# A change to a kernel

A Trainium2 kernel in raw Bass. Each change is traced through the code before it is run; then its result is given, and at the end why.

## The inputs

From the reference program:

~~~python
kernel_name = 'mk_pixart_seq_d4_seqx_r8_919e9a'
~~~

The reference program's inputs, by name, type and shape:

~~~text
x: float32 [8, 256, 128]
cond_1024: float32 [8, 128]
ctx_768: float32 [8, 1601, 96]
L0_xcond_ln1_w: float32 [128]
L0_xcond_ln1_b: float32 [128]
L0_xcond_g1_w: float32 [128, 128]
L0_xcond_g1_b: float32 [128]
L0_xcond_b1_w: float32 [128, 128]
L0_xcond_b1_b: float32 [128]
L0_xcond_ln2_w: float32 [128]
L0_xcond_ln2_b: float32 [128]
L0_xcond_g2_w: float32 [128, 128]
L0_xcond_g2_b: float32 [128]
L0_xcond_b2_w: float32 [128, 128]
L0_xcond_b2_b: float32 [128]
L0_xcond_sa_wq: float32 [128, 1024]
L0_xcond_sa_wkv: float32 [128, 2048]
L0_xcond_sa_wo: float32 [1024, 128]
L0_xcond_sa_bo: float32 [128]
L0_xcond_ca_lnc_w: float32 [96]
L0_xcond_ca_lnc_b: float32 [96]
L0_xcond_ca_wq: float32 [128, 1024]
L0_xcond_ca_wkv: float32 [96, 2048]
L0_xcond_ca_wo: float32 [1024, 128]
L0_xcond_ca_bo: float32 [128]
L0_xcond_ff_w1: float32 [128, 512]
L0_xcond_ff_b1: float32 [512]
L0_xcond_ff_w2: float32 [512, 128]
L0_xcond_ff_b2: float32 [128]
L1_xcond_W_ada: float32 [128, 768]
L1_xcond_b_ada: float32 [768]
L1_xcond_W_qkv: float32 [128, 384]
L1_xcond_b_qkv: float32 [384]
L1_xcond_W_proj: float32 [128, 128]
L1_xcond_b_proj: float32 [128]
L1_xcond_W_ctx: float32 [96, 128]
L1_xcond_b_ctx: float32 [128]
L1_xcond_W_q: float32 [128, 128]
L1_xcond_W_k: float32 [128, 128]
L1_xcond_W_v: float32 [128, 128]
L1_xcond_W_out: float32 [128, 128]
L1_xcond_b_out: float32 [128]
L1_xcond_W_fc1: float32 [128, 512]
L1_xcond_b_fc1: float32 [512]
L1_xcond_W_fc2: float32 [512, 128]
L1_xcond_b_fc2: float32 [128]
L2_xcond_n1_w: float32 [128, 256]
L2_xcond_n1_b: float32 [256]
L2_xcond_n2_w: float32 [128, 256]
L2_xcond_n2_b: float32 [256]
L2_xcond_n3_w: float32 [128, 256]
L2_xcond_n3_b: float32 [256]
L2_xcond_q1: float32 [128, 1024]
L2_xcond_k1: float32 [128, 1024]
L2_xcond_v1: float32 [128, 1024]
L2_xcond_o1_w: float32 [1024, 128]
L2_xcond_o1_b: float32 [128]
L2_xcond_q2: float32 [128, 1024]
L2_xcond_k2: float32 [96, 1024]
L2_xcond_v2: float32 [96, 1024]
L2_xcond_o2_w: float32 [1024, 128]
L2_xcond_o2_b: float32 [128]
L2_xcond_ff_w1: float32 [128, 1024]
L2_xcond_ff_b1: float32 [1024]
L2_xcond_ff_w2: float32 [512, 128]
L2_xcond_ff_b2: float32 [128]
L3_xcond_adaln_w: float32 [1152, 128]
L3_xcond_adaln_b: float32 [1152]
L3_xcond_qn_w: float32 [8]
L3_xcond_qn_b: float32 [8]
L3_xcond_kn_w: float32 [8]
L3_xcond_kn_b: float32 [8]
L3_xcond_ca_in_w: float32 [384, 128]
L3_xcond_ca_in_b: float32 [384]
L3_xcond_ca_out_w: float32 [128, 128]
L3_xcond_ca_out_b: float32 [128]
L3_xcond_cond_w: float32 [128, 96]
L3_xcond_cond_b: float32 [128]
L3_xcond_w1: float32 [512, 128]
L3_xcond_w3: float32 [512, 128]
L3_xcond_w2: float32 [128, 512]
~~~

## The kernel

This version passes the check below. Parts that the changes do not touch are left out, as marked.

~~~python
from contextlib import ExitStack
from dataclasses import dataclass
import concourse.bass as bass
from concourse import mybir
F32 = mybir.dt.float32
BF16 = mybir.dt.bfloat16
F16 = mybir.dt.float16
ALU = mybir.AluOpType
ACT = mybir.ActivationFunctionType
AX = mybir.AxisListType
P = 128
B, N, D = 8, 256, 128
M, DC = 1601, 96
H = 16
QT = N // P
CT = -(-M // P)
LAST = M - (CT - 1) * P
# ... lines 18 to 24 stand in the diff
    def __init__(self, sub, wide, cross, rope=False, src=None, time=0.0):
        self.sub, self.wide, self.cross, self.rope, self.src, self.time = sub, wide, cross, rope, src, time
        self.heads = 2 if wide else 4
        self.units = H // self.heads
        self.keys = M if cross else N
# ... lines 30 to 36 stand in the diff
        cuts = [-(-self.keys * i // pieces) for i in range(pieces + 1)]
        self.kc = [(a, b - a) for a, b in zip(cuts, cuts[1:])]
        self.ops = 1 + len(self.kc)
        per = 4 if cross or not wide else 2
        self.vjobs = [(t, min(per, self.kt - t)) for t in range(0, self.kt, per)]
        self.jobs = self.wide_jobs() if wide else self.narrow_jobs()
        kinds = [kind for kind, _, _ in self.jobs]
        self.shift_job = kinds.index("shift")
        self.last_max = len(kinds) - 1 - kinds[::-1].index("max")
        if wide:
            self.last_op = len(kinds) - 1 - kinds[::-1].index("op")
            self.last_low = len(kinds) - 1 - kinds[::-1].index("low")
            self.first_val = kinds.index("val")
            self.last_val = len(kinds) - 1 - kinds[::-1].index("val")
            self.sum_job = kinds.index("sum")
    def wide_jobs(self):
# ... lines 53 to 64 left out
        return out + [("shift", 0, 0)] + vals[2:] + end
    def narrow_jobs(self):
        if not self.cross:
            return [("max", (h, None), 0) for h in range(4)] + [("shift", 0, 0)]
        out = [("max", (h, q), k) for g in (0, 2) for q in range(QT) for k in range(len(self.kc)) for h in (g, g + 1)]
        return out + [("shift", 0, 0)]
    def rows(self, t):
# ... lines 72 to 77 stand in the diff
        6: Attention(6, True, False, time=7.0), 7: Attention(7, True, True, time=26.0)}
NARROW = {3: Attention(3, False, False, time=6.0), 4: Attention(4, False, True, src=0, time=21.0),
          9: Attention(9, False, False, time=6.0), 10: Attention(10, False, True, src=1, time=21.0)}
ATT = {**WIDE, **NARROW}
# ... lines 82 to 85 left out
BEFORE = {s: ATTS[i - 1] for i, s in enumerate([*sorted(ATT), END]) if i}
def prelude(s):
    if s == 0:
        return [("load", 0, 0), ("stats", 0, 0), ("ln", 0, 0)]
    out = []
    t, before = ATT.get(s), BEFORE[s]
    if not before.wide:
        out += [("turn", s, q) for q in range(QT)] + [("back", s, 0)]
    out.append(("project", s, 0))
    if s == 1:
        out += [("ctx", s, j) for j in range(8)] + [("gate", s, 0)]
    if t and t.src is not None:
        out += [("src", s, j) for j in range(len(t.kc))] + [("keys", s, j) for j in range(len(t.kc))]
        out += [("val", s, j) for j in range(len(t.vjobs))]
    if s - 1 in FFN:
        hidden = 2 if FFN[s - 1] < 2 else 4
        out += [("stats", s - 1, 0), ("ln", s - 1, 0)] + [("ff", s - 1, j) for j in range(hidden)] + [("ffout", s - 1, 0)]
    if s == END:
        return out
    out += [("stats", s, 0), ("ln", s, 0)]
    if s == 9:
        out += [("hn", s, 0), ("hn", s, 1)]
    if t.src is None and not t.wide:
        out += [("keys", s, 0)]
    if not t.wide:
        out += [("queries", s, 0)]
    if t.src is None and not t.wide:
        out += [("val", s, 0)]
    return out
QUIET = ("load", "stats", "low")
def takes_bank(kind):
    return kind not in QUIET
# ... lines 118 to 126 left out
def make_units():
    out, chunk, wide_at, narrow_at = [], 0, 0, 0
# ... lines 129 to 137 left out
UNITS = make_units()
# ... lines 139 to 154 left out
def make_order():
    out = []
    begins, ends, expanded, values_at, scores_at, scored, done = {}, {}, {}, {}, {}, {}, {}
# ... lines 158 to 160 left out
    def place_prelude(s, u, begin):
        nonlocal free
        at = free
# ... lines 164 to 167 left out
        for m in order:
# ... lines 169 to 171 left out
            if kind in ("turn", "project"):
                at = max(at, ends[BEFORE[s].sub, u])
            if kind == "keys" and ATT[s].cross and u % 2:
                at = max(at, expanded[s, u - 1] + 3.0)
            at += {("ctx", 4): 6.0, ("hn", 1): 5.0, ("ffout", 0): 2.5}.get((kind, j), 0.0)
            put(at, "pre", s, u, m)
            at += AFTER[kind] + (5.0 if kind == "project" and BEFORE[s].wide else 0.0)
        free = begins[s, u] = at
    def place_scores(un):
        for c in range(un.t.chunks):
            g = un.chunk + c
            if g < SLOTS:
# ... lines 184 to 191 stand in the diff
                if un.n and un.p == 0:
                    at = max(at, begins[un.t.sub, un.u] + (4.0 if un.t.wide else 9.0))
# ... lines 194 to 201 stand in the diff
        floor = scored[n - 2] + 0.001 if n >= 2 else -100.0 + 20.0 * n
        if un.p == 0:
            floor = max(floor, begins[t.sub, un.u])
        kinds = [kind for kind, _, _ in t.jobs]
        if not t.wide:
            before = [one for one in UNITS[:n] if not one.t.wide][-NK_SLOTS:]
            expand = begins[t.sub, un.u]
            if len(before) == NK_SLOTS:
                expand = max(expand, scored[before[0].n] + 0.001)
# ... lines 211 to 239 left out
        for j, kind in enumerate(kinds):
# ... lines 241 to 259 left out
    for un in UNITS:
# ... lines 261 to 268 left out
        for pair in range(t.pairs):
# ... lines 270 to 279 left out
def of_kind(s, kind):
    return [m for m, (k, _, _) in enumerate(prelude(s)) if k == kind]
def last_of(s, u):
    return LAST_UNIT[s, u]
def op_job(t, i):
    return t.jobs.index(("op", i, 1 if t.rope else 0))
def holds(one):
    if one[0] == "pre":
        kind, sub, j = prelude(one[1])[one[3]]
        on_act = kind in ("ctx", "src", "val", "back") or kind == "ff" and (FFN[sub] < 2 or j % 2 == 0)
        return "ACT" if on_act else "DVE", one
    t, j = UNITS[one[1]].t, one[2]
    kind, i, k = t.jobs[j]
# ... lines 293 to 298 stand in the diff
        self.wide = [un for un in UNITS if un.t.wide]
        self.narrow = [un for un in UNITS if not un.t.wide]
        for time, i, one in static:
            place = {"pre": self.pre, "job": self.job, "scores": self.scores, "values": self.values,
                     "close": self.close, "scale": self.scale, "copy": self.copy, "expand": self.expand,
                     "mask": self.mask}[one[0]]
            place((time, i), one)
    def part(self, engine, stream, due, what, dur, deps, lat=0.1):
        self.parts[engine, what] = (dur, lat, deps)
# ... lines 308 to 316 stand in the diff
        kind, sub, j = prelude(s)[m]
        t, before = ATT.get(s), BEFORE.get(s)
        here = lambda k: ("pre", s, u, k)
        pe, act, dve = ("PE", one), ("ACT", one), ("DVE", one)
        def on(engine, dur, *deps, what=one, lat=0.1):
            self.part(engine, "pre", due, what, dur, deps, lat)
        if kind == "load":
            on("DVE", 0.4, *([("SP", ("pre", 1, u - u % 2 - 1, of_kind(1, "ctx")[-1]))] if u >= 2 else []))
        elif kind == "stats":
            first = ("first", s, u, m)
            on("DVE", 0.8, what=first)
            on("POOL", 1.0, ("DVE", first))
# ... lines 329 to 332 left out
        elif kind == "ctx":
            if j in (0, 4):
                first = ("first", s, u, m)
# ... lines 336 to 353 left out
        elif kind in ("keys", "queries"):
# ... lines 355 to 413 left out
    def job(self, due, one):
        un, j = UNITS[one[1]], one[2]
        t, n = un.t, un.n
        kind, i, k = t.jobs[j]
# ... lines 418 to 424 left out
    def wide_job(self, due, one, un, t, n, j, kind, i, k, pe):
        at = un.wide_at
# ... lines 427 to 455 left out
        elif kind == "val":
            back = 2 if t.cross else VS_SLOTS
# ... lines 458 to 472 left out
    def narrow_job(self, due, one, un, t, n, j, kind, i, k, pe):
        if kind == "max":
            self.part("PE", "max", due, one, 0.21 if t.cross else 0.3, [("POOL", ("mask", n)), ("SP", ("expand", n))], 0.2)
            old = [("DVE", ("job", n - 2, UNITS[n - 2].t.shift_job))]
            self.part("DVE", "max", due, one, 0.58 if t.cross else 0.68, [pe, *old])
            return
        maxima = [("DVE", ("job", n, m)) for m in range(j)]
        old = self.narrow[un.narrow_at - 1] if un.narrow_at else None
        self.part("DVE", "shift", due, one, 0.2, maxima + ([("PE", ("job", old.n, old.t.shift_job))] if old else []))
        self.part("PE", "shift", due, one, 0.55, [("DVE", one)], 0.2)
        self.part("ACT", "shift", due, one, 1.6, [pe])
    def scores(self, due, one):
# ... lines 485 to 491 stand in the diff
            if t.wide:
# ... lines 493 to 509 stand in the diff
            elif un.p == 0:
                deps += [("ACT", ("pre", t.sub, un.u, m)) for m in of_kind(t.sub, "val")]
                if t.cross:
                    deps.append(("POOL", ("pre", t.sub, un.u, of_kind(t.sub, "val")[0])))
# ... lines 514 to 525 stand in the diff
        n = one[1]
        un = UNITS[n]
        deps = [("PE", ("values", n, un.t.pairs - 1))]
        if un.p == 0 and n:
            old = UNITS[n - 1]
            s = [*sorted(ATT), END][[*sorted(ATT), END].index(old.t.sub) + 1]
            deps.append(("PE", ("pre", s, old.u, of_kind(s, "project" if old.t.wide else "turn")[-1])))
        self.part("ACT", "close", due, one, 0.4, deps)
    def scale(self, due, one):
        un = UNITS[one[1]]
        self.part("POOL", "scale", due, one, 0.75, [("DVE", ("job", un.n, un.t.sum_job)), ("ACT", ("close", un.n))])
    def copy(self, due, one):
        un = UNITS[one[1]]
        self.part("SP", "copy", due, one, 1.4, [("ACT", ("job", un.n, un.t.last_op))], 2.2)
    def expand(self, due, one):
        un = UNITS[one[1]]
        deps = []
        if un.narrow_at >= NK_SLOTS:
            old = self.narrow[un.narrow_at - NK_SLOTS]
            deps.append(("PE", ("scores", old.chunk + old.t.chunks - 1)))
        if un.p == 0:
            s = un.t.sub
            deps.append(("DVE", ("pre", s, un.u, of_kind(s, "queries")[0])))
        self.part("SP", "expand", due, one, 4.1, deps, 2.2)
    def mask(self, due, one):
        un = UNITS[one[1]]
        deps = [("SP", ("expand", un.n))]
        if un.narrow_at >= QM_SLOTS:
# ... lines 554 to 566 stand in the diff
                    continue
                best = None
                for q in queues[e]:
# ... lines 570 to 580 stand in the diff
                    continue
# ... lines 582 to 592 stand in the diff
                events.append((now + dur, 0, e, what))
                events.append((now + dur + lat, 1, e, what))
            assert events, (left, [(e, [q[0][q[1]][1] for q in queues[e] if q[1] < len(q[0])]) for e in engines])
            events.sort(key=lambda x: x[0])
            now = events[0][0]
            while events and events[0][0] <= now + 1e-9:
                _, landed, e, what = events.pop(0)
                if landed:
                    done.add((e, what))
                    left -= 1
                    if (e, what) in owner:
                        banks.append(owner.pop((e, what)))
# ... lines 605 to 636 left out
R_PARTS = (0, 32, 64)
R_COLS = -(-R_END // 3) * P
R_USED = -(-R_VB // 3) * P
# ... lines 640 to 649 left out
class Count:
    def __init__(self, sem, steps, credit=0):
        self.sem, self.credit, self.base, self.total = sem, credit, {}, 0
# ... lines 653 to 655 left out
    def at(self, key, c=0):
        return self.base[key] + c + self.credit
def build(nc, a):
    with ExitStack() as ctx:
        def sb(name, shape, dt=F32):
            return ctx.enter_context(nc.sbuf_tensor(name, shape, dt))
        def psum(name, shape):
            return ctx.enter_context(nc.psum_tensor(name, shape, F32))
# ... lines 664 to 666 left out
        rows = sb("rows", [R_PARTS[-1] + 1, R_USED])
# ... lines 668 to 709 left out
        v_few = sb("v_few", [P, VS_SLOTS, QT, P])
        qop = sb("qop", [P, 2, 4, N], F16)
        weight_sum = sb("weight_sum", [P, 2, N])
        raw = sb("raw", [P, 2, BANK])
# ... lines 714 to 720 stand in the diff
        k_few = sb("k_few", [P, 2, 2, N], F16)
        q_split = sb("q_split", [P, 2, 2, N], F16)
        nk = sb("nk", [P, NK_SLOTS, MP], F16)
        nq = sb("nq", [P, NK_SLOTS, N], F16)
        qm = sb("qm", [P, QM_SLOTS, 4, N], F16)
# ... lines 726 to 736 left out
        ff_g_flat = ff_g[:, :, :].rearrange("p f n -> p (f n)")
        gate_diag = ff_g_flat[:, 0:3 * P].rearrange("p (a d) -> p a d", a=3)
        hn = ff_h_flat[:, 0:N].rearrange("p (h d) -> p h d", d=8)
        hn_cen = ff_g_flat[:, 0:N].rearrange("p (h d) -> p h d", d=8)
# ... lines 741 to 749 stand in the diff
        mod_raw = ff_h_flat[:, 0:N_MOD * B].rearrange("p (m b) -> p m b", b=B)
        mod_scale = ff_g_flat[:, 0:12 * B].rearrange("p (m b) -> p m b", b=B)
        def per_unit(name, of, credit=0):
# ... lines 753 to 755 left out
        def kinds_of(kind, n=1):
            return lambda s, u: n * sum(k == kind for k, _, _ in prelude(s))
        job_full = Count(sem("job_full"), [("all", len(RING_AT))])
        slot_free = [Count(sem(f"slot_free{r}"), [("all", BANK_USES[r])], 1) for r in range(RING)]
        rope_step = per_unit("rope_step", lambda un: 3 * un.t.ops if un.t.rope else 0, 1)
# ... lines 761 to 764 left out
        exp_done = per_unit("exp_done", lambda un: un.t.chunks)
        av_done = per_unit("av_done", lambda un: un.t.pairs)
        weight_step = per_unit("weight_step", lambda un: un.t.adds(un.t.pairs - 1) if un.t.wide else 0)
# ... lines 768 to 827 left out
        def item_of(s, u, kind, j=0):
# ... lines 829 to 846 left out
        def kop_of(un):
            return (x_kop if un.t.cross else kop_few)[:, un.n % 2, :, :]
        def cop_of(un):
            return (x_cop if un.t.cross else cop_few)[:, un.n % 2, :, :]
# ... lines 851 to 863 left out
        def reuse_attn(engine, un):
# ... lines 865 to 868 left out
            engine.wait_ge(*full(item_of_prelude(s, old.u, "project" if old.t.wide else "turn")))
# ... lines 870 to 877 left out
        def _(sp):
# ... lines 879 to 894 left out
            def load_weights(un):
                z, blob = un.wide_at % 2, a[f"wide{un.t.sub}"]
                sets = 2 if un.t.rope else 1
                to = stage[:, z, 0:sets, :]
# ... lines 899 to 903 left out
                sp.dma_start(to[:, :, W_K:W_K + P], src[:, :, SK:SV]).then_inc(stage_in[z].sem, 16)
# ... lines 905 to 919 left out
            def wait(what):
                sp.wait_ge(*what)
                sp.sem_inc(waited_sp, 1)
            def program():
                for one in ORDER_OF["SP"]:
# ... lines 925 to 941 left out
                    elif one[0] == "expand":
                        un = UNITS[one[1]]
                        s, u, z = un.t.sub, un.u, un.narrow_at % NK_SLOTS
                        if un.narrow_at >= NK_SLOTS:
                            old = narrow_before(un, NK_SLOTS)
                            wait((scores_full.sem, scores_full.at(old.n, old.t.chunks)))
                        if un.p == 0:
                            wait(taken(item_of(s, u, "queries")))
                        k, q = split_of(s, u, "keys"), split_of(s, u, "queries")
                        part = slice(32 * un.p, 32 * un.p + 32)
                        for block_, of_k, of_q in ((1, 0, 0), (2, 1, 0), (3, 0, 1)):
                            to = slice(32 * block_, 32 * block_ + 32)
                            sp.dma_start(nq[to, z, :], q[part, of_q, :]).then_inc(nq_in[z].sem, 16)
                        for block_, of_k, of_q in ((1, 0, 0), (2, 1, 0), (3, 0, 1)):
                            to = slice(32 * block_, 32 * block_ + 32)
                            sp.dma_start(nk[to, z, 0:un.t.keys], k[part, of_k, 0:un.t.keys]).then_inc(nk_in[z].sem, 16)
                    elif one[0] == "pre":
                        _, s, u, m = one
                        kind, _, j = prelude(s)[m]
                        if kind == "project" and BEFORE[s].wide:
                            now = last_unit(BEFORE[s].sub, u)
# ... lines 963 to 1010 left out
        def _(pool):
# ... lines 1012 to 1031 left out
            def program():
                def pre(one):
# ... lines 1034 to 1042 left out
                    elif kind == "stats":
# ... lines 1044 to 1046 left out
                        pool.tensor_tensor(var[:, :], mv[:, :, 1], eps[:, 0:QT], ALU.add).then_inc(var_ready.sem, 1)
                        pool.wait_ge(var_ready.sem, var_ready.at((s, u), n))
                        pool.tensor_tensor(rstd[:, :], var[:, :], minus_half[:, 0:QT], ALU.pow).then_inc(rstd_ready.sem, 1)
                    elif kind == "hn" and j == 0:
                        pool.wait_ge(hn_step.sem, hn_step.at((s, u), 4))
                        pool.tensor_tensor(hn_var[:, :], hn_var[:, :], eps1[:, :], ALU.add)\
# ... lines 1053 to 1056 left out
                    elif kind == "val" and j == 0 and ATT[s].cross:
                        pool.wait_ge(*full(one))
                        pool.sem_inc(waited_pool, 1)
                        pool.memset(x_nv[:, u % 2, :, NINE * H:V_COLS], 0.0)
                        pool.memset(x_nv[:, u % 2, :, 0:NINE * H].rearrange("p t (h c) -> p t h c", c=NINE)[:, :, :, 8], 1.0)\
# ... lines 1062 to 1083 stand in the diff
                    pool.wait_ge(*taken(("job", un.n, un.t.sum_job)))
                    pool.wait_ge(o_copied.sem, o_copied.at(un.n, 1))
                    pool.tensor_tensor(attn[:, un.p, :], attn[:, un.p, :], o_inv[:, un.wide_at % 2, :], ALU.mult)\
                        .then_inc(wide_out.sem, 1)
                def mask_queries(un):
                    z = un.narrow_at % NK_SLOTS
                    pool.wait_ge(nq_in[z].sem, nq_in[z].at(un.n, 48))
                    if un.narrow_at >= QM_SLOTS:
                        old = narrow_before(un, QM_SLOTS)
                        pool.wait_ge(scores_full.sem, scores_full.at(old.n, old.t.chunks))
                    pool.tensor_tensor(qm[:, un.narrow_at % QM_SLOTS, :, :], nq[:, z, :].unsqueeze(1).broadcast_to([P, 4, N]),
# ... lines 1095 to 1107 left out
        def _(pe):
            def mm(out, lhs, rhs, start, stop):
                return pe.matmul(out, lhs, rhs, start=start, stop=stop, skip_group_check=True)
# ... lines 1111 to 1118 left out
            def program():
                def stored(s, u, m):
                    pe.wait_ge(*taken(("pre", s, u, m)))
                def pre(one):
# ... lines 1123 to 1147 left out
                    elif kind == "val" and ATT[s].cross:
                        last_tile = sum(ATT[s].vjobs[j]) - 1
# ... lines 1150 to 1155 left out
                    elif kind == "back":
                        for half in latest([("pre", s, u, m - QT + q) for q in range(QT)]):
                            pe.wait_ge(*taken(half))
                    elif kind == "project" and BEFORE[s].wide:
                        now = last_unit(BEFORE[s].sub, u)
                        pe.wait_ge(wide_out.sem, wide_out.at(now.n, 1))
                        pe.wait_ge(wo_in.sem, wo_in.at(now.n - now.p, 16))
# ... lines 1163 to 1233 left out
                def wide_job(one):
# ... lines 1235 to 1248 left out
                    if kind == "max":
                        pe.wait_ge(*taken(("job", n, op_job(t, k + 1))))
# ... lines 1251 to 1254 left out
                    if kind == "sum":
                        pe.wait_ge(weight_step.sem, weight_step.at(n, t.adds(t.pairs - 1)))
# ... lines 1257 to 1283 left out
                def narrow_job(one):
# ... lines 1285 to 1295 left out
                    out = ring[:, bank(one), :]
                    if kind == "shift":
                        for q in range(QT):
                            last = mm(out[0:32, q * P:(q + 1) * P], max_cols[:, q, :], ident, True, True)
                    else:
                        h, q = i
                        a0, w = t.kc[k]
                        for m, qq in enumerate(range(QT) if q is None else [q]):
                            last = mm(out[:, m * w:(m + 1) * w], qm[:, un.narrow_at % QM_SLOTS, h, qq * P:(qq + 1) * P],
                                      nk[:, z, a0:a0 + w], True, True)
                    last.then_inc(job_full.sem, 1)
# ... lines 1307 to 1313 stand in the diff
                            pe.wait_ge(c_in[z].sem, c_in[z].at(n, 32))
                            pe.sem_inc(waited_pe, 1)
# ... lines 1316 to 1333 stand in the diff
                    t = un.t
                    if pair == 0:
                        if t.wide:
                            pe.wait_ge(*taken(("job", n, t.last_val)))
                        elif un.p == 0:
                            vals = [m for m, (kind, _, _) in enumerate(prelude(t.sub)) if kind == "val"]
                            for one in latest([("pre", t.sub, un.u, m) for m in vals]):
                                pe.wait_ge(*taken(one))
                            if t.cross:
# ... lines 1343 to 1356 stand in the diff
                                c0 = NINE * (4 * un.p + h)
                                vals, to = v[0:r, k, c0:c0 + 32], o_acc[h * 32:(h + 1) * 32, 0:N]
                            last = mm(to, vals, w, k == 0, k == t.kt - 1)
                    last.then_inc(av_done.sem, 1)
                for one in ORDER_OF["PE"]:
                    if one[0] == "pre":
                        pre(one)
                    elif one[0] == "job":
                        (wide_job if UNITS[one[1]].t.wide else narrow_job)(one)
                    elif one[0] == "scores":
# ... lines 1367 to 1371 left out
        def _(act):
# ... lines 1373 to 1377 left out
            def program():
# ... lines 1379 to 1388 left out
                def pre(one):
# ... lines 1390 to 1394 left out
                    if kind == "keys" and j == 0 and ATT[s].cross and u % 2:
                        now = last_unit(s, u - 1)
# ... lines 1397 to 1418 left out
                    elif kind == "val":
                        t = ATT[s]
                        to = (x_nv if t.cross else nv_few)[:, u % 2, :, :]
# ... lines 1422 to 1438 left out
                def wide_job(one):
# ... lines 1440 to 1444 left out
                    if kind == "val":
                        act.wait_ge(*full(one))
                        store_values(t, values_of(un), ring[:, bank(one), :], *t.vjobs[i], False).then_inc(*release(one))
# ... lines 1448 to 1458 left out
                    for h in range(2):
# ... lines 1460 to 1463 left out
                        else:
                            a0, w = t.kc[i - 1]
                            last = copy(kop_of(un)[part, h, a0:a0 + w], ring[part, bank(one), 0:w])
                    last.then_inc(op_high.sem, 1)
                def shift_queries(one):
                    un = UNITS[one[1]]
                    if un.t.jobs[one[2]][0] != "shift":
                        return
                    act.wait_ge(*full(one))
                    for h in range(4):
                        last = copy(qm[0:32, un.narrow_at % QM_SLOTS, h, :], ring[0:32, bank(one), 0:N], scale=head_part[0:32, h:h + 1])
                    last.then_inc(*release(one))
# ... lines 1476 to 1496 stand in the diff
                    if un.p == 0:
                        reuse_attn(act, un)
                    act.wait_ge(av_done.sem, av_done.at(n, un.t.pairs))
                    copy(attn[:, un.p, :], o_acc[:, 0:N]).then_inc(o_copied.sem, 1)
                for one in ORDER_OF["ACT"]:
                    if one[0] == "pre":
                        pre(one)
                    elif one[0] == "job":
                        (wide_job if UNITS[one[1]].t.wide else shift_queries)(one)
                    elif one[0] == "scores":
# ... lines 1507 to 1511 left out
        def _(dve):
# ... lines 1513 to 1529 left out
            dve.tensor_tensor(mod_raw, mod_psum, wide_cols(C_MODB, N_MOD), ALU.add).then_inc(mod_step, 1)
            dve.wait_ge(mod_step, 2)
            dve.tensor_scalar(mod_scale, mod_raw[:, 0:24:2, :], 1.0, None, ALU.add).then_inc(mod_step, 1)
# ... lines 1533 to 1537 left out
            dve.tensor_tensor(by_mod[:, 1:24:2, :], mod_scale, mod_raw[:, 1:24:2, :], ALU.add).then_inc(mod_step, 1)
            dve.wait_ge(mod_step, 5)
            def program():
# ... lines 1541 to 1548 left out
                def tokens(one):
# ... lines 1550 to 1553 left out
                    to = x[:, u % 2, :, :]
# ... lines 1555 to 1558 left out
                    dve.tensor_tensor(to, to, y, ALU.add).then_inc(*release(one))
                def norm(one):
# ... lines 1561 to 1564 left out
                    else:
                        done = [i for i, (k, _, _) in enumerate(prelude(s)[:m]) if k in ("project", "ffout")]
                        dve.wait_ge(*taken(("pre", s, u, done[-1])))
# ... lines 1568 to 1585 left out
                def modulate(one, sub):
                    _, s, u, m = one
                    dve.wait_ge(*full(one))
                    dve.tensor_scalar(h_t[:, u % 2, :], ring[:, bank(one), 0:N], mod_flat[:, u, 2 * sub:2 * sub + 1],
                                      mod_flat[:, u, 2 * sub + 1:2 * sub + 2], ALU.mult, ALU.add).then_inc(*release(one))
                tiles = [(t, P if t < CT - 1 else LAST) for t in range(CT)]
                def context(one, j):
# ... lines 1593 to 1604 left out
                    elif j == 4:
                        dve.wait_ge(ctx_mv_ready.sem, ctx_mv_ready.at((s, u), 1))
                        dve.wait_ge(ctx_rstd_ready.sem, ctx_rstd_ready.at((s, u), 1))
                        dve.wait_ge(*full(("pre", s, u, m - 1)))
                        for t, n in tiles:
                            rows_ = ctx_in[0:n, t, :]
# ... lines 1611 to 1629 left out
                def headnorm(one, j):
# ... lines 1631 to 1635 left out
                    if one[0] == "second":
                        dve.wait_ge(hn_rstd_ready.sem, hn_rstd_ready.at((s, u), 2))
                        dve.tensor_tensor(hn[:, :, :], hn_cen[:, :, :], spread_(hn_rstd), ALU.mult).then_inc(hn_step.sem, 1)
# ... lines 1639 to 1641 left out
                    if j == 1:
                        dve.tensor_copy(n_t[:, u % 2, :], ring[:, r, 0:N]).then_inc(*release(one))
                        return
                    dve.tensor_copy(hn[:, :, :], ring[:, r, 0:N].rearrange("p (h d) -> p h d", d=8)).then_inc(*release(one))
                    dve.wait_ge(*taken(one))
                    dve.tensor_reduce(hn_sum[:, :], hn[:, :, :], AX.X, ALU.add).then_inc(hn_step.sem, 1)
# ... lines 1648 to 1654 left out
                    dve.tensor_reduce(hn_var[:, :], hn_sq[:, :, :], AX.X, ALU.add).then_inc(hn_step.sem, 1)
                def feed_forward(one, sub, j):
# ... lines 1657 to 1660 left out
                    dve.wait_ge(*taken(("pre", s, u, m - 1)))
# ... lines 1662 to 1667 left out
                def ff_output(one, sub):
# ... lines 1669 to 1671 left out
                    if s != END:
                        dve.tensor_tensor(x[:, u % 2, :, :], x[:, u % 2, :, :], y, ALU.add).then_inc(*release(one))
# ... lines 1674 to 1678 left out
                    dve.tensor_tensor(x_out[:, u % 2, :, :], x[:, u % 2, :, :], xn[:, :, :], ALU.add).then_inc(x_out_ready.sem, 1)
                def low_half(one, kind, j):
# ... lines 1681 to 1683 left out
                    to = split_of(s, u, kind)
                    dve.wait_ge(split_high.sem, split_high.at((s, u), splits_before(s, m) + 1))
                    dve.scalar_tensor_tensor(to[:, 1, a0:a0 + w], ring[:, bank(one), 0:w],
                                             narrow_b[:, col, NARROW_AT[s]:NARROW_AT[s] + 1], to[:, 0, a0:a0 + w],
                                             ALU.add, ALU.subtract).then_inc(*release(one))
# ... lines 1689 to 1706 left out
                def pre(one):
# ... lines 1708 to 1743 left out
                def turn_pairs(one, un, j, i, k):
# ... lines 1745 to 1753 left out
                    dve.wait_ge(*taken(("job", n, j - 1)))
                    dve.wait_ge(rope_step.sem, rope_step.at(n, 3 * i + 1))
                    dve.tensor_tensor(v, v, products, ALU.add).then_inc(rope_step.sem, 2)
                def job(one):
# ... lines 1758 to 1779 left out
                def maxima(un, out):
                    t = un.t
                    for done in latest([("job", un.n, j) for j, (kind, _, _) in enumerate(t.jobs) if kind == "max"]):
                        dve.wait_ge(*taken(done))
                    src = max_part[:, un.n % 2, 0:t.heads * QT, 0:len(t.kc)].rearrange("p (h q) k -> p h q k", q=QT)
                    dve.tensor_reduce(out, src, AX.X, ALU.max, negate=True).then_inc(max_ready.sem, 1)
                def shifts(un):
                    if un.t.wide:
                        if un.wide_at:
                            old = wide_before(un)
                            dve.wait_ge(*full(("job", old.n, old.t.shift_job)))
                        maxima(un, pair_cols[:, :, 0:65:64].rearrange("p q h -> p h q"))
                        return
                    if un.narrow_at:
                        old = narrow_before(un, 1)
                        dve.wait_ge(*full(("job", old.n, old.t.shift_job)))
                    maxima(un, max_cols[:, :, :].rearrange("p q (h r) -> p h q r", r=8)[:, :, :, 0])
                def invert(one, un):
# ... lines 1798 to 1800 left out
                    dve.reciprocal(o_inv[:, un.wide_at % 2, :], ring[:, bank(one), 0:N]).then_inc(*release(one))
# ... lines 1802 to 1816 left out
def _wide_blob(wq, wk, wv, wo, rope):
    import numpy as np
    out = np.zeros((H // 2, P, STAGE if rope else SQS + P), np.float32)
    for g in range(H // 2):
        pair = slice(g * P, (g + 1) * P)
# ... lines 1822 to 1840 left out
def kernel(**inputs):
# ... lines 1842 to 1855 left out
        for half in range(2):
# ... lines 1857 to 1882 left out
    half = FF * P
# ... lines 1884 to 1896 left out
    rows = np.zeros((R_PARTS[-1] + 1, R_COLS), f32)
# ... lines 1898 to 1903 left out
    for n, one in enumerate(narrow):
# ... lines 1905 to 1947 left out
~~~

## The check

Each version is built for the chip and then run in the instruction-level simulator with its race detector on. The run must end, and the outputs must be finite and agree with the reference within bounds. A version can fail by a data race, a semaphore race, a deadlock, NaN or inf, wrong values, a read of memory that it has not written, or a refusal by the build. The simulator fills memory that was never written with NaN and refuses most reads of bytes that still belong to an earlier tile. The race detector takes semaphore waits and drains, with what follows from them, as order. Queue order serves between TensorE's matmuls and transposes, except in the row-tile case below; on another engine it does not order a compute instruction's write after an earlier compute instruction's read, whatever the distance. It also counts as data races, when nothing orders them, two engines on one PSUM bank and 32-partition quadrant, reads included; two matmuls from different row tiles of one tiling mode into one bank and quadrant; and two Pool instructions in which different Q7 cores both read or both write the same 16 partitions, the cores being counted from each operand's start partition. A wait on an engine's compute instruction covers its earlier compute instructions. Most reads of SBUF or PSUM bytes last written under another tensor's name are refused, padding included.

## Change 1, to the kernel above

~~~diff
--- before.py
+++ after.py
@@ -18,7 +18,9 @@
 MP = CT * P
 FF = 4
 BANK = 512
-RING, SLOTS, PROBS = 3, 2, 4
+RING, SLOTS, PROBS = 5, 3, 8
+HALF = RING - 1
+STAY = 1.0
 NK_SLOTS, QM_SLOTS, VS_SLOTS = 3, 2, 4
 EPS0, EPS1 = 1e-5, 1e-6
 class Attention:
@@ -30,7 +32,7 @@
         self.kt = -(-self.keys // P)
         self.pairs = -(-self.kt // 2)
         self.halves = 1 if wide else 2
-        self.chunks = self.pairs * self.halves
+        self.chunks = self.kt * self.halves
         self.scale = float((64 if wide else 8) ** -0.5)
         self.dk = DC if (cross and wide) else D
         pieces = -(-self.keys // BANK)
@@ -72,6 +74,8 @@
         return min(P, self.keys - t * P)
     def tiles(self, pair):
         return range(2 * pair, min(2 * pair + 2, self.kt))
+    def chunks_of(self, pair):
+        return range(2 * pair * self.halves, min(2 * pair + 2, self.kt) * self.halves)
     def adds(self, pair):
         return 1 + 2 * pair - (pair == self.pairs - 1 and self.kt % 2)
 WIDE = {0: Attention(0, True, False, rope=True, time=8.0), 1: Attention(1, True, True, rope=True, time=28.0),
@@ -184,8 +188,8 @@
                 at = -0.02 + 0.01 * g
             else:
                 prev, cb = CHUNKS[g - SLOTS]
-                half = prev.t.halves == 2 and prev.t.cross and cb % 2 == 0
-                at = values_at[prev.n, cb // prev.t.halves] - 0.001 - half * 0.5 * prev.t.time / prev.t.pairs
+                t = prev.t
+                at = values_at[prev.n, 0] - 0.001 + (cb / t.chunks) * t.time * (t.cross or 0.5)
                 if not un.t.wide and not un.t.cross and un.p:
                     at = values_at[prev.n, 0] + 0.10 + 0.01 * c
             if c == 0:
@@ -194,8 +198,11 @@
                 scores_at[un.n] = at
             else:
                 at = max(at, scores_at[un.n] + 0.0001 * c)
+            at = max(at, done.get("scores", at) + 0.0001)
+            if c == 0:
+                scores_at[un.n] = at
             put(at, "scores", g)
-            scored[un.n] = at
+            scored[un.n] = done["scores"] = at
     def place_jobs(un):
         t, n = un.t, un.n
         first, value = scores_at[n], values_at[n, 0]
@@ -293,6 +300,14 @@
     if kind == "op" and not (t.rope and k == 0):
         return "DVE", ("job", one[1], t.jobs.index(("low", i, 0)))
     return "ACT" if kind in ("shift", "val") else "DVE", one
+def narrow_result(one):
+    if one[0] == "pre":
+        return prelude(one[1])[one[3]][0] in ("ln", "hn", "queries", "back", "project", "ffout")
+    t = UNITS[one[1]].t
+    kind, i, k = t.jobs[one[2]]
+    return kind in ("shift", "sum") or kind == "op" and (i == 0 or not t.cross) or kind == "val" and t.vjobs[i][1] <= 2
+def in_tiles(what):
+    return what[0] == "values" or what[0] == "job" and UNITS[what[1]].t.jobs[what[2]][0] == "sum"
 class Plan:
     def __init__(self, static):
         self.parts, self.streams, self.begun = {}, {}, {}
@@ -308,9 +323,10 @@
         self.streams.setdefault(engine, {}).setdefault(stream, []).append((due, what))
     def chunk_parts(self, g):
         un, c = CHUNKS[g]
-        out = [("PE", ("values", un.n, c // un.t.halves))]
+        pair = c // un.t.halves // 2
+        out = [("PE", ("values", un.n, pair))]
         if un.t.wide:
-            out.append(("POOL", ("values", un.n, c)))
+            out.append(("POOL", ("values", un.n, pair)))
         return out
     def pre(self, due, one):
         _, s, u, m = one
@@ -485,7 +501,6 @@
         g = one[1]
         un, c = CHUNKS[g]
         t, n = un.t, un.n
-        pair = c // t.halves
         deps = []
         if c == 0:
             deps.append(("ACT", ("job", n, t.shift_job)))
@@ -493,17 +508,16 @@
                 deps.append(("SP", ("copy", n)))
         if g >= SLOTS:
             deps.append(("ACT", ("scores", g - SLOTS)))
-        tiles = len(t.tiles(pair))
-        self.part("PE", "scores", due, one, (0.45 if t.wide else 0.23) * tiles, deps, 0.2)
+        self.part("PE", "scores", due, one, 0.44 if t.wide else 0.22, deps, 0.2)
         deps = [("PE", one)]
         if g >= PROBS:
             deps += self.chunk_parts(g - PROBS)
-        self.part("ACT", "exp", due, one, 1.02 if tiles == 2 else 0.6, deps)
+        self.part("ACT", "exp", due, one, 0.58, deps)
     def values(self, due, one):
         _, n, pair = one
         un = UNITS[n]
         t = un.t
-        deps = [("ACT", ("scores", un.chunk + pair * t.halves + k)) for k in range(t.halves)]
+        deps = [("ACT", ("scores", un.chunk + c)) for c in t.chunks_of(pair)]
         if pair == 0:
             if t.wide:
                 deps.append(("ACT", ("job", n, t.last_val)))
@@ -514,12 +528,11 @@
             if n:
                 deps.append(("ACT", ("close", n - 1)))
         tiles = len(t.tiles(pair))
-        self.part("PE", "values", due, one, 0.53 * tiles, deps, 0.25)
+        self.part("PE", "values", due, one, 0.43 * tiles, deps, 0.25)
         if t.wide:
-            deps = [("ACT", ("scores", un.chunk + pair))]
             if pair == 0 and un.wide_at:
                 old = self.wide[un.wide_at - 1]
-                deps.append(("PE", ("job", old.n, old.t.sum_job)))
+                deps = [*deps[:t.chunks_of(0)[-1] + 1], ("PE", ("job", old.n, old.t.sum_job))]
             adds = t.adds(pair) - (t.adds(pair - 1) if pair else 0)
             self.part("POOL", "add", due, one, 1.3 * adds, deps)
     def close(self, due, one):
@@ -554,13 +567,17 @@
             old = self.narrow[un.narrow_at - QM_SLOTS]
             deps.append(("PE", ("scores", old.chunk + old.t.chunks - 1)))
         self.part("POOL", "mask", due, one, 1.95, deps)
+    def choose(self, banks, what):
+        if HALF in banks and narrow_result(what):
+            return HALF
+        return next((r for r in banks if r != HALF), None)
     def run(self):
         engines = ["PE", "ACT", "DVE", "POOL", "SP"]
         queues = {e: [[sorted(q), 0] for q in self.streams[e].values()] for e in engines}
         order = {e: [] for e in engines}
         done, busy = set(), {e: False for e in engines}
         banks, seen, uses, owner = list(range(RING)), {}, [0] * RING, {}
-        events, now, left = [], 0.0, len(self.parts)
+        events, now, left, tiled = [], 0.0, len(self.parts), False
         while left:
             for e in engines:
                 if busy[e]:
@@ -570,11 +587,13 @@
                     if q[1] == len(q[0]):
                         continue
                     due, what = q[0][q[1]]
+                    if e == "PE" and in_tiles(what) != tiled:
+                        due = due[0] + STAY, due[1]
                     if best and best[0] <= due:
                         continue
                     if any(d not in done for d in self.parts[e, what][2]):
                         continue
-                    if e == "PE" and what[0] in ("pre", "job") and not banks:
+                    if e == "PE" and what[0] in ("pre", "job") and self.choose(banks, what) is None:
                         continue
                     best = due, what, q
                 if best is None:
@@ -582,11 +601,15 @@
                 _, what, q = best
                 q[1] += 1
                 dur, lat, _ = self.parts[e, what]
+                if e == "PE":
+                    dur += 0.1 * (in_tiles(what) != tiled)
+                    tiled = in_tiles(what)
                 order[e].append(what)
                 self.begun[e, what] = now
                 busy[e] = True
                 if e == "PE" and what[0] in ("pre", "job"):
-                    r = banks.pop(0)
+                    r = self.choose(banks, what)
+                    banks.remove(r)
                     seen[what] = len(seen), r, uses[r]
                     uses[r] += 1
                     owner[holds(what)] = r
@@ -714,7 +737,7 @@
         max_part = sb("max_part", [P, 2, 8, 4])
         pair_cols = sb("pair_cols", [P, QT, 65])
         max_cols = sb("max_cols", [P, QT, 32])
-        probs = sb("probs", [P, PROBS, 2 * BANK])
+        probs = sb("probs", [P, PROBS, BANK])
         o_inv = sb("o_inv", [P, 2, N])
         attn = sb("attn", [P, H // 2, N])
         nv_few = sb("nv_few", [P, 2, QT, V_COLS])
@@ -741,9 +764,9 @@
         hn_sq = ff_g_flat[:, N:2 * N].rearrange("p (h d) -> p h d", d=8)
         o_rows = ff_g_flat[:, 2 * N:3 * N].rearrange("p (q d) -> p q d", q=QT)
         o_turned = ff_g_flat[:, 3 * N:4 * N]
-        scores = psum("scores", [P, 2 * SLOTS, BANK])
+        scores = psum("scores", [P, SLOTS, BANK])
         ring = psum("ring", [P, RING, BANK])
-        o_acc = psum("o_acc", [P, BANK])
+        o_acc = ring[:, HALF, N:2 * N]
         mod_w = region[:, 0:N_MOD * P].rearrange("p (m c) -> p m c", c=P)
         cond_silu = o_inv[:, 0, 0:B]
         mod_flat = mod_ab[:, :, :, :].rearrange("p b u m -> p (b u) m")
@@ -1062,22 +1085,20 @@
                             .then_inc(ones_set.sem, 1)
                 def add_weights(un, pair):
                     t, n = un.t, un.n
-                    g = un.chunk + pair
-                    pool.wait_ge(exp_done.sem, exp_done.at(n, pair + 1))
+                    pool.wait_ge(exp_done.sem, exp_done.at(n, t.chunks_of(pair)[-1] + 1))
                     done = t.adds(pair - 1) if pair else 0
                     if pair == 0 and un.wide_at:
                         old = wide_before(un)
                         pool.wait_ge(*full(("job", old.n, old.t.sum_job)))
                     for k in t.tiles(pair):
                         rows_ = t.rows(k)
-                        at = (k % 2) * BANK
                         total = weight_sum[0:rows_, :, :].rearrange("p h n -> p (h n)")
                         if k == 0:
                             continue
-                        before = probs[0:rows_, g % PROBS, 0:BANK] if k == 1 else total
+                        before = probs[0:rows_, un.chunk % PROBS, :] if k == 1 else total
                         if k > 1:
                             pool.wait_ge(weight_step.sem, weight_step.at(n, done))
-                        pool.tensor_tensor(total, before, probs[0:rows_, g % PROBS, at:at + BANK], ALU.add)\
+                        pool.tensor_tensor(total, before, probs[0:rows_, (un.chunk + k) % PROBS, :], ALU.add)\
                             .then_inc(weight_step.sem, 1)
                         done += 1
                 def divide(un):
@@ -1307,7 +1328,7 @@
                 def make_scores(g):
                     un, c = CHUNKS[g]
                     t, n, z = un.t, un.n, un.n % 2
-                    pair, half = c // t.halves, c % t.halves
+                    k, half = c // t.halves, c % t.halves
                     if c == 0:
                         pe.wait_ge(*taken(("job", n, t.shift_job)))
                         if t.wide:
@@ -1316,18 +1337,16 @@
                     if g >= SLOTS:
                         old, co = chunk_before(g, SLOTS)
                         pe.wait_ge(exp_done.sem, exp_done.at(old.n, co + 1))
-                    first = 2 * (g % SLOTS)
-                    for k in t.tiles(pair):
-                        r = t.rows(k)
-                        if t.wide:
-                            out = scores[0:r, first + k % 2, :]
-                            for h in range(2):
-                                mm(out[:, h * N:(h + 1) * N], kop_of(un)[:, h, k * P:k * P + r], qop[:, z, h, :], True, False)
-                                last = mm(out[:, h * N:(h + 1) * N], cop_of(un)[:, h, k * P:k * P + r], qop[:, z, 2 + h, :],
-                                          False, True)
-                        else:
-                            last = mm(scores[0:r, first + k % 2, :], nk[:, un.narrow_at % NK_SLOTS, k * P:k * P + r],
-                                      qm[:, un.narrow_at % QM_SLOTS, 2 * half:2 * half + 2, :], True, True)
+                    r = t.rows(k)
+                    out = scores[0:r, g % SLOTS, :]
+                    if t.wide:
+                        for h in range(2):
+                            mm(out[:, h * N:(h + 1) * N], kop_of(un)[:, h, k * P:k * P + r], qop[:, z, h, :], True, False)
+                            last = mm(out[:, h * N:(h + 1) * N], cop_of(un)[:, h, k * P:k * P + r], qop[:, z, 2 + h, :],
+                                      False, True)
+                    else:
+                        last = mm(out, nk[:, un.narrow_at % NK_SLOTS, k * P:k * P + r],
+                                  qm[:, un.narrow_at % QM_SLOTS, 2 * half:2 * half + 2, :], True, True)
                     last.then_inc(scores_full.sem, 1)
                 def weigh_values(n, pair):
                     un = UNITS[n]
@@ -1343,14 +1362,13 @@
                                 pe.wait_ge(ones_set.sem, ones_set.at((t.sub, un.u), 1))
                         if n:
                             pe.wait_ge(o_copied.sem, o_copied.at(n - 1, 1))
-                    pe.wait_ge(exp_done.sem, exp_done.at(n, (pair + 1) * t.halves))
+                    pe.wait_ge(exp_done.sem, exp_done.at(n, t.chunks_of(pair)[-1] + 1))
                     v = values_of(un)
                     for k in t.tiles(pair):
-                        r, at = t.rows(k), k % 2
+                        r = t.rows(k)
                         for h in range(t.heads):
-                            g = un.chunk + pair * t.halves + h // 2
-                            slot = g % PROBS
-                            w = probs[0:r, slot, at * BANK + (h % 2) * N:at * BANK + (h % 2 + 1) * N]
+                            g = un.chunk + k * t.halves + h // 2
+                            w = probs[0:r, g % PROBS, (h % 2) * N:(h % 2 + 1) * N]
                             if t.wide:
                                 vals, to = v[0:r, k, h * 64:(h + 1) * 64], o_acc[h * 64:(h + 1) * 64, 0:N]
                             else:
@@ -1476,21 +1494,15 @@
                 def exps(g):
                     un, c = CHUNKS[g]
                     t, n = un.t, un.n
-                    pair = c // t.halves
                     act.wait_ge(scores_full.sem, scores_full.at(n, c + 1))
                     if g >= PROBS:
                         old, co = chunk_before(g, PROBS)
-                        act.wait_ge(av_done.sem, av_done.at(old.n, co // old.t.halves + 1))
+                        pair = co // old.t.halves // 2
+                        act.wait_ge(av_done.sem, av_done.at(old.n, pair + 1))
                         if old.t.wide:
-                            act.wait_ge(weight_step.sem, weight_step.at(old.n, old.t.adds(co)))
-                    to = probs[:, g % PROBS, :].rearrange("p (k n) -> p k n", k=2)
-                    src = scores[:, 2 * (g % SLOTS):2 * (g % SLOTS) + 2, :]
-                    last_tile = t.tiles(pair)[-1]
-                    r = t.rows(last_tile)
-                    if len(t.tiles(pair)) == 2:
-                        to, src = to[0:r, :, :], src[0:r, :, :]
-                    else:
-                        to, src = to[0:r, 0, :], src[0:r, 0, :]
+                            act.wait_ge(weight_step.sem, weight_step.at(old.n, old.t.adds(pair)))
+                    r = t.rows(c // t.halves)
+                    to, src = probs[0:r, g % PROBS, :], scores[0:r, g % SLOTS, :]
                     act.activation(to, src, ACT.Exp, scale=t.scale).then_inc(exp_done.sem, 1)
                 def close(n):
                     un = UNITS[n]
~~~

### Trace

1. Diff in order.
   - Constants: RING 3→5, SLOTS 2→3, PROBS 4→8; new HALF = 4 and STAY.
   - `Attention.chunks` is now one chunk per key tile (times halves); `chunks_of` is added.
   - `place_scores`: due times and a monotone clamp.
   - `narrow_result`, `in_tiles`: classify ring results and tiled PE work.
   - `Plan`: `chunk_parts`, the `scores`/`values` dependencies, durations, `choose`, bank selection.
   - Buffers: `probs` [P, 8, 512]; PSUM `scores` [P, 3, 512], `ring` [P, 5, 512]; `o_acc` becomes `ring[:, HALF, N:2 * N]`.
   - Pool `add_weights`, PE `make_scores` and `weigh_values`, ACT `exps`: new indices and wait counts.

2. Space. `probs` was 4 × 1024 × 4 = 16384 bytes per partition and is now 8 × 512 × 4 = 16384, so there is no growth. PSUM was 4 + 3 + 1 = 8 banks and is now 3 + 5 = 8 banks. It fits exactly, because `o_acc` has no bank of its own any more.

3. Chunk counts. Self attention has keys 256, kt 2, pairs 1: wide gives 2 chunks, narrow 4. Cross attention has keys 1601, kt 13, pairs 7: wide gives 13, narrow 26. `chunks_of` for narrow cross:
   - pair 0 is range(0, 4);
   - pair 3 is range(12, 16);
   - pair 6 is range(24, min(14, 13) * 2) = range(24, 26).

   The PE wait `t.chunks_of(pair)[-1] + 1` is 4, 16 and 26, covering each chunk read. For wide cross, pair 6 waits 13. These counts agree with one `exp_done` increment per chunk.

4. Does `probs` get overwritten early? `exps(g)` waits `av_done` for `co // halves // 2 + 1`. For narrow cross co = 14 that is pair 3, whose chunks 12..15 include 14. For wide co = 5 it is pair 2, and `weight_step` waits adds(2) = 5, after Pool has added tiles 0..5. For co = 12, adds(6) = 1 + 12 - 1 = 12, which is the last add. The first tile is read by the k = 1 add as `probs[..., un.chunk % PROBS, :]`, inside pair 0, whose adds(0) = 1. Eight slots hold pair 0's at most four chunks. Closed by those two waits.

5. Scores slots. Chunk g writes bank g % 3 and waits `exp_done` of chunk g - 3. ACT reads `scores[0:r, g % SLOTS, :]`, one bank, after `scores_full` reaches c + 1. With g = 0, 1, 2 no earlier chunk's reader exists yet; g = 3 waits exp 0; g = 25 waits exp 22. The row extent r is the same on write and read: the last tile has 1601 - 1536 = 65 rows. PE and ACT stay ordered per bank. Matmul output is 512 fp32, one bank, legal.

6. Planner dependencies. For wide pair 0, `deps[:t.chunks_of(0)[-1] + 1]` keeps the first 2 entries, exactly the two chunk entries, then adds the old sum job. For later pairs all chunk entries remain. Can the bank choice starve? A result that is not narrow uses banks 0..3, and a narrow one may use either kind. Each bank comes back when its holder lands, so no cycle appears in the printed lines.

7. Bank HALF. Ring jobs of the kinds "ln", "hn", "queries", "back", "project", "ffout", "shift", "sum", some "op" and small "val" may take bank 4 at columns 0:256. `o_acc` takes columns 256:512 of that same bank. Column ranges are disjoint, so bytes do not overlap. Does anything order the engines by bank?

   Waits in `weigh_values`: at pair 0 the value jobs, `ones_set` where used and `o_copied` of n - 1; at every pair `exp_done`. None names `slot_free[HALF]` or the release of whatever result sits in bank 4. `Plan.values` likewise lists score chunks, values and close, without asking what holds HALF, and `choose` only asks whether HALF is in `banks`, not whether `o_acc` is open.

8. Follow one case. During a cross unit, values pairs 0..6 are spread over its whole time, about 21 to 28 in plan units, while another batch element's prelude interleaves on PE. An "ln" result with HALF free gets bank 4: PE writes columns 0:256 and increments `job_full`. DVE in `modulate` then waits `full(one)` and reads `ring[:, bank(one), 0:N]` across 128 partitions. PE goes on to `weigh_values` for the next pair, whose `exp_done` wait comes from ACT and says nothing about this DVE read. PE therefore writes `o_acc`, bank 4, all quadrants, unordered with DVE's read of bank 4. The Trainium skill's PSUM page states that two engines on the same bank and quadrant collide even at disjoint columns, and that the hardware does not arbitrate. The check counts exactly this as a data race.

9. A second pairing. `close(n)` on ACT reads `o_acc[:, 0:N]` after `av_done`. The wide "sum" job is also a narrow result, and `invert` on DVE reads it at `ring[:, bank(one), 0:N]`, waiting for its own job. Pool joins both in `divide`, but only afterwards. If the sum took bank 4, ACT and DVE read one bank with no order between them. PE's next narrow job into bank 4 also waits only for the earlier ring holder, so it can write during the ACT copy. The body of PE's ring-slot wait is left out, but `slot_free` is incremented by `release(one)`, while `close` increments only `o_copied`.

10. Accumulation bits. `mm(to, vals, w, k == 0, k == t.kt - 1)` keeps a group open from tile 0 to 12. The shift job uses `True, True`. The PSUM page says such a start clears the bits of the whole bank in the quadrants written. A narrow result in bank 4 between pairs would make the next values matmul overwrite the partial sum. This is a second fault, wrong numbers, which would show only in the outputs.

11. Weighing. The index arithmetic for probs, scores and weights holds, and space is unchanged. The sharing of bank 4 has no ordering wait in either direction. Over eight batch elements and many units, at least one interleaving of a HALF result with an open or closing `o_acc` is practically certain, and it is reported while running, before outputs are compared. The forecast is a PSUM bank conflict reported as a data race; cleared accumulation bits rank second.

Verdict before the run: it fails with a data race (chance of passing: 6 in 100).

### Result

The version failed with a data race.

~~~text
PsumBankConflict: PSUM bank conflict (core 0): DVE READ(ring) and the earlier PE WRITE(ring) both use PSUM bank 7, partitions 0-31, and nothing orders them: the earlier instruction is PE instruction #82 and engine DVE is only synchronized with PE instructions through #69.
Prior Instruction I-10501 :  PE Matmult out=[dt.float32@ring_set+2304:[[2560, 64], [1, 256]]] in=[dt.float32@probs_set+512:[[4096, 128], [1, 256]], dt.float32@v_few_set+128:[[1024, 128], [1, 64]]] start_tensor_calc=False stop_tensor_calc=True tile_size=(128, 64) tile_position=(0, 0) 
Current Instruction I-80649 : DVE TensorTensor wait:S[job_full]>=22 out=[dt.float32@ring_set+2048:[[2560, 128], [1, 256]]] in=[dt.float32@ring_set+2048:[[2560, 128], [1, 256]], dt.float32@rope_sin_set:[[1601, 128], [1, 256]]] op=AluOpType.mult  update:S[rope_step]++1
~~~

## Trying a fix

Steps 7 and 8 found it. Ring offsets 2304 and 2048 are columns 256 and 0 of `HALF`, PSUM bank 7. DVE's rope multiply is ordered only through PE #69; the values matmul is #82. A separate `o_acc` bank also cures steps 9 and 10.

~~~diff
--- before.py
+++ after.py
@@ -19,5 +19,5 @@
 FF = 4
 BANK = 512
-RING, SLOTS, PROBS = 5, 3, 8
+RING, SLOTS, PROBS = 4, 3, 8
 HALF = RING - 1
 STAY = 1.0
@@ -571,5 +571,5 @@
         if HALF in banks and narrow_result(what):
             return HALF
-        return next((r for r in banks if r != HALF), None)
+        return next(iter(banks), None)
     def run(self):
         engines = ["PE", "ACT", "DVE", "POOL", "SP"]
@@ -767,5 +767,5 @@
         scores = psum("scores", [P, SLOTS, BANK])
         ring = psum("ring", [P, RING, BANK])
-        o_acc = ring[:, HALF, N:2 * N]
+        o_acc = psum("o_acc", [P, BANK])
         mod_w = region[:, 0:N_MOD * P].rearrange("p (m c) -> p m c", c=P)
         cond_silu = o_inv[:, 0, 0:B]
~~~

PSUM holds 3 + 4 + 1 = 8 banks, and no ring result can touch the accumulator's bank or its accumulation bits. `HALF` is now 3, a full bank that any result may take, so no free bank is withheld. The new order over four banks could stall the planner, but the passing version managed with three. The larger risk is a count in a left-out line that the early stop hid; the printed `chunks_of` and `adds` counts agree. Chance of passing: 85 in 100.

The patched version passed the check.

The run confirms that with `o_acc` in its own bank the check passes; the patched version was not run on a chip. The patch cures the fault and adds no wait. It gives up the fifth ring bank, so one result fewer can be held at once, and keeps three `scores` banks, eight `probs` slots and one chunk per key tile. The `choose` hunk was not tested alone; `HALF` is now only a preference.

## Why change 1 failed

Two engines on one PSUM bank and 32-partition quadrant need an order even where their columns are disjoint. The check counts this. The Trainium skill's PSUM page says the same of the chip: a TensorE write with a VectorE read collides, gives error 1004 and mostly wrong read data. On a chip the results would be harmed if the two overlap in time (not run). Before the change, `o_acc = psum("o_acc", [P, BANK])` kept the accumulator out of the ring.

The trace in hindsight. The forecast was right. Steps 7 and 8 decided it: bank `HALF` holds both users, and "None names `slot_free[HALF]`". That "None" is slightly too wide: a value job of at most two tiles may itself sit in `HALF`, and the wait for it at pair 0 then covers that holder, but no later result that takes the bank. Step 8 followed an "ln" result in a cross unit. The message shows the same pairing of engines, but with a rope result and with `v_few`, values that likely belong to a wide self-attention unit. Step 9 rested partly on the left-out PE slot wait, and its pairing of ACT with DVE was not reached. Step 10's cleared bits were not reached either. The patched version has neither fault, since `o_acc` has its own bank. Its pass also bears out steps 3 to 5 in the simulator: it keeps the new chunk, `probs` and `scores` counts.

To carry over. When a PSUM accumulator is moved into a spare half of a bank that other engines read or write, look for waits by bank and quadrant in both directions, since disjoint columns give no protection, and check whether another start flag there falls inside its open group.
